# A change to a kernel

A Trainium2 kernel in Tile for eight cores. Each change is traced through the code before it is run; then its result is given, and at the end why.

## The inputs

From the reference program:

~~~python
kernel_name = 'mk_xattn_ffn_d1_seqx_r4_bf0003'
~~~

The reference program's inputs, by name, type and shape, before any split over the cores:

~~~text
x: bfloat16 [32, 112, 256]
ctx_768: bfloat16 [32, 375, 192]
L0_xattn_Wq: bfloat16 [256, 512]
L0_xattn_Wk: bfloat16 [192, 512]
L0_xattn_Wv: bfloat16 [192, 512]
L0_xattn_Wout: bfloat16 [512, 256]
L0_xattn_bout: bfloat16 [256]
L0_ffn_Wr: bfloat16 [256, 8]
L0_ffn_rb: bfloat16 [8]
L0_ffn_W1: bfloat16 [8, 256, 512]
L0_ffn_W2: bfloat16 [8, 512, 256]
L0_ffn_W3: bfloat16 [8, 256, 512]
L0_ffn_Ws1: bfloat16 [256, 512]
L0_ffn_Ws2: bfloat16 [512, 256]
L0_ffn_Ws3: bfloat16 [256, 512]
~~~

## The kernel

This version passes the check below.

~~~python
import concourse.bass as bass
import concourse.tile as tile
from concourse import mybir
from concourse import replica_groups as rg
from concourse import dve_ops
from concourse.masks import make_identity, make_upper_triangular
BF = mybir.dt.bfloat16
F32 = mybir.dt.float32
HF = mybir.dt.float16
ACT = mybir.ActivationFunctionType
ALU = mybir.AluOpType
AX = mybir.AxisListType
NB, T, D, S, C, H, DH = 4, 112, 256, 375, 192, 8, 64
J = 125
TOK = NB * T
E, HID = 8, 512
HT = 2 * T
BIG = 3.0e38
NMIN = 32
ETS = mybir.EngineType
GENG = [ETS.PE, ETS.Activation, ETS.DVE, ETS.Pool]
SHARD = ("core_a", "core_b", "hbm")
def input_shard_spec():
    return {"x": (SHARD, None, None), "ctx_768": (SHARD, None, None)}
def kernel(tc, ins, outs):
    nc = tc.nc
    x_in, ctx_in = ins["x"], ins["ctx_768"]
    out = outs[0]
    with tc.sbuf_pool(name="const", bufs=1) as cp, tc.sbuf_pool(name="work", bufs=3) as wp:
        x = cp.tile([T, NB, D], BF, name="x")
        ctx = cp.tile([J, NB, 3, C], BF, name="ctx")
        wq = cp.tile([128, 2, 512], BF, name="wq")
        wk = cp.tile([96, 2, 512], BF, name="wk")
        wv = cp.tile([96, 2, 512], BF, name="wv")
        wo = cp.tile([128, 4, D], BF, name="wo")
        cr = ctx_in[:, :, :].rearrange("b (p r) c -> p b r c", r=3)
        nc.sync.dma_start(out=ctx[:, 0:1], in_=cr[:, 0:1])
        nc.scalar.dma_start(out=x[:], in_=x_in[:, :, :].rearrange("b t d -> t b d"))
        nc.sync.dma_start(out=wk[:], in_=ins["L0_xattn_Wk"][:, :].rearrange("(k p) n -> p k n", p=96))
        nc.scalar.dma_start(out=wq[:], in_=ins["L0_xattn_Wq"][:, :].rearrange("(k p) n -> p k n", p=128))
        nc.sync.dma_start(out=wv[:], in_=ins["L0_xattn_Wv"][:, :].rearrange("(k p) n -> p k n", p=96))
        nc.sync.dma_start(out=ctx[:, 1:4], in_=cr[:, 1:4])
        bout = cp.tile([T, D], BF, name="bout")
        rb = cp.tile([T, E], BF, name="rb")
        wr = cp.tile([128, 2, E], BF, name="wr")
        nc.sync.dma_start(out=bout[:], in_=ins["L0_xattn_bout"][:].unsqueeze(0).to_broadcast([T, D]))
        nc.sync.dma_start(out=rb[:], in_=ins["L0_ffn_rb"][:].unsqueeze(0).to_broadcast([T, E]))
        nc.sync.dma_start(out=wr[:], in_=ins["L0_ffn_Wr"][:, :].rearrange("(k p) n -> p k n", p=128))
        nc.sync.dma_start(out=wo[:], in_=ins["L0_xattn_Wout"][:, :].rearrange("(k p) n -> p k n", p=128))
        ident = cp.tile([128, 128], BF, name="ident")
        w1 = cp.tile([128, 9, 2, HID], BF, name="w1")
        w3 = cp.tile([128, 9, 2, HID], BF, name="w3")
        w2 = cp.tile([128, 9, 4, D], BF, name="w2")
        nc.sync.dma_start(out=w1[:, 8], in_=ins["L0_ffn_Ws1"][:, :].rearrange("(k p) n -> p k n", p=128))
        nc.sync.dma_start(out=w3[:, 8], in_=ins["L0_ffn_Ws3"][:, :].rearrange("(k p) n -> p k n", p=128))
        nc.sync.dma_start(out=w2[:, 8], in_=ins["L0_ffn_Ws2"][:, :].rearrange("(k p) n -> p k n", p=128))
        for e in range(E):
            nc.sync.dma_start(out=w1[:, e], in_=ins["L0_ffn_W1"][e, :, :].rearrange("(k p) n -> p k n", p=128))
            nc.sync.dma_start(out=w3[:, e], in_=ins["L0_ffn_W3"][e, :, :].rearrange("(k p) n -> p k n", p=128))
            nc.sync.dma_start(out=w2[:, e], in_=ins["L0_ffn_W2"][e, :, :].rearrange("(k p) n -> p k n", p=128))
        idh = cp.tile([128, 128], HF, name="idh")
        mhalf = cp.tile([T, NB], F32, name="mhalf")
        qT = cp.tile([128, 4, TOK], HF, name="qT")
        kT = cp.tile([128, 4, NB, S], HF, name="kT")
        v = cp.tile([J, NB, 3, H, DH + 1], HF, name="v")
        ctxT = cp.tile([96, NB, 2, 3, J], BF, name="ctxT")
        xb = cp.tile([T, NB, D], F32, name="xb")
        oT = cp.tile([128, NB, 4, T], HF, name="oT")
        x1 = cp.tile([T, NB, D], F32, name="x1")
        xnT = cp.tile([128, 2, TOK], HF, name="xnT")
        x2T = cp.tile([128, 2, TOK], HF, name="x2T")
        mv = cp.tile([T, 2, NB, 2], F32, name="mv")
        rz = cp.tile([T, NB, 2, 4], F32, name="rz")
        rs = cp.tile([T, 2, NB], F32, name="rs")
        def ln_stats(src, i, b):
            st = wp.tile([T, 6], F32, name="bnst")
            nc.vector.bn_stats(out=st[:], in_=src)
            nc.vector.bn_aggr(out=mv[:, i, b, :], in_=st[:])
        def ln_rstd(i, lo, hi):
            nc.vector.tensor_scalar(out=rs[:, i, lo:hi], in0=mv[:, i, lo:hi, 1], scalar1=1e-5, scalar2=None, op0=ALU.add)
            nc.gpsimd.tensor_tensor(out=rs[:, i, lo:hi], in0=rs[:, i, lo:hi], in1=mhalf[:, 0:hi - lo], op=ALU.pow)
        def ln_apply(dst, src, i, b):
            nc.vector.tensor_scalar(out=dst, in0=src, scalar1=mv[:, i, b, 0:1], scalar2=rs[:, i, b:b + 1], op0=ALU.subtract, op1=ALU.mult)
        xn = cp.tile([T, NB, D], HF, name="xn")
        x2 = cp.tile([128, NB, D], HF, name="x2")
        yT = [cp.tile([128, 2, 704], BF, name=f"yT{i}") for i in range(2)]
        mine = cp.tile([T, NB, D], BF, name="mine")
        every = cp.tile([T, NB, 8, D], BF, name="every")
        orr = out[:, :, :].rearrange("(r b) t d -> t b r d", r=8)
        zz = cp.tile([128, 512], BF, name="zz")
        lt = cp.tile([T, T], BF, name="lt")
        ones = cp.tile([T, 128], BF, name="ones")
        iota1 = cp.tile([128, 256], BF, name="iota1")
        iota8 = cp.tile([T, E], F32, name="iota8")
        slots = cp.tile([T, 2 * HT], HF, name="slots")
        exs = [cp.tile([J, 3, 2, 4, 128], BF, name=f"ex{i}") for i in range(2)]
        class Half:
            pass
        ybuf = [cp.tile([128, 2, 256], BF, name=f"ye{i}") for i in range(5)]
        hs = []
        for i in range(2):
            q = Half()
            q.i, q.b0, q.t0 = i, 2 * i, i * HT
            q.rkm = cp.tile([128, 2, E], F32, name=f"rkm{i}")
            q.ns, q.offv = {}, {}
            q.sp = [nc.tensor.shape_register(i * E + e) for e in range(E)]
            q.sa = [nc.scalar.shape_register(i * E + e) for e in range(E)]
            q.sv = [nc.vector.shape_register(i * E + e) for e in range(E)]
            q.sw = [nc.vector.shape_register(16 + i * E + e) for e in range(E)]
            hs.append(q)
        A, B = hs
        with tc.psum_pool(name="ps", bufs=4) as pp:
            def consts():
                for t in exs:
                    nc.gpsimd.memset(t[:, :, :, :, T:128], 0.0)
                nc.gpsimd.memset(v[:, :, :, :, DH:DH + 1], 1.0)
                nc.gpsimd.tensor_tensor(out=xb[:], in0=x[:], in1=bout[:].unsqueeze(1).to_broadcast([T, NB, D]), op=ALU.add)
                nc.gpsimd.memset(x2[96:128], 0.0)
                nc.gpsimd.memset(ones[:], 1.0)
                make_upper_triangular(nc, lt[:], val=1.0, diag=False)
                nc.gpsimd.iota(iota1[:], pattern=[[1, 256]], base=1, channel_multiplier=0, allow_small_or_imprecise_dtypes=True)
                nc.gpsimd.iota(iota8[:], pattern=[[1, E]], base=0, channel_multiplier=0, allow_small_or_imprecise_dtypes=True)
                nc.gpsimd.iota(slots[:], pattern=[[1, 2 * HT]], base=0, channel_multiplier=0, allow_small_or_imprecise_dtypes=True)
                for q in hs:
                    nc.gpsimd.memset(q.rkm[:], 0.0)
                for t in ybuf:
                    nc.gpsimd.memset(t[:], 0.0)
            def load_ctx(b, eng="v"):
                pt = pp.tile([96, 2, 3, 128], BF, name="mm")
                for r in range(3):
                    for k in range(2):
                        nc.tensor.transpose(pt[:, k, r, 0:J], ctx[:, b, r, k * 96:(k + 1) * 96], ident[:J, :J])
                (nc.scalar.copy if eng == "a" else nc.vector.tensor_copy)(out=ctxT[:, b], in_=pt[:, :, :, 0:J])
            def kproj(b, m, eng):
                pk = pp.tile([128, S], F32, name="mm")
                for k in range(2):
                    nc.tensor.matmul(pk[:], wk[:, k, m * 128:(m + 1) * 128], ctxT[:, b, k].rearrange("p r j -> p (r j)"), start=k == 0, stop=k == 1)
                if eng == "a":
                    nc.scalar.copy(out=kT[:, m, b, :], in_=pk[:])
                else:
                    nc.vector.tensor_copy(out=kT[:, m, b, :], in_=pk[:])
            def vproj(b, r, eng):
                pv = pp.tile([J, 512], F32, name="mm")
                for k in range(2):
                    nc.tensor.matmul(pv[:], ctxT[:, b, k, r, :], wv[:, k, :], start=k == 0, stop=k == 1)
                src = pv[:].rearrange("p (h d) -> p h d", h=H)
                if eng == "a":
                    nc.scalar.copy(out=v[:, b, r, :, 0:DH], in_=src)
                else:
                    nc.vector.tensor_copy(out=v[:, b, r, :, 0:DH], in_=src)
            def qtrans(h):
                pt = pp.tile([128, 2, HT], HF, name="mm")
                for b in range(2):
                    for k in range(2):
                        nc.tensor.transpose(pt[:, k, b * T:(b + 1) * T], xn[:, 2 * h + b, k * 128:(k + 1) * 128], idh[:T, :T])
                nc.vector.tensor_copy(out=xnT[:, :, h * HT:(h + 1) * HT], in_=pt[:])
            def qproj(h, m, eng):
                hs_ = slice(h * HT, (h + 1) * HT)
                pq = pp.tile([128, HT], F32, name="mm")
                for k in range(2):
                    nc.tensor.matmul(pq[:], wq[:, k, m * 128:(m + 1) * 128], xnT[:, k, hs_], start=k == 0, stop=k == 1)
                (nc.scalar.copy if eng == "a" else nc.vector.tensor_copy)(out=qT[:, m, hs_], in_=pq[:])
            def scores(b, r):
                ex = exs[b % 2]
                if 1:
                    s = pp.tile([J, 2, 512], F32, name="s", bufs=2)
                    for m in range(4):
                        for g in range(2):
                            nc.tensor.matmul(s[:, g, m * T:(m + 1) * T], kT[g * 64:(g + 1) * 64, m, b, r * J:(r + 1) * J],
                                             qT[g * 64:(g + 1) * 64, m, b * T:(b + 1) * T], start=True, stop=True)
                    nc.scalar.activation(out=ex[:, r, :, :, 0:T], in_=s[:, :, 0:4 * T].rearrange("p g (m t) -> p g m t", m=4), func=ACT.Exp, scale=0.125)
            def av(b):
                ex = exs[b % 2]
                pos_[b] = []
                for g in range(2):
                    po = pp.tile([128, 4, 128], F32, name="mm")
                    for m in range(4):
                        for r in range(3):
                            nc.tensor.matmul(po[:, m, 0:DH + 1], ex[:, r, g, m, :], v[:, b, r, 2 * m + g, :], start=r == 0, stop=r == 2)
                    pos_[b].append(po)
            def norm(b):
                o = wp.tile([T, 4, 2, DH], HF, name="o", bufs=2)
                for g, po in enumerate(pos_[b]):
                    nc.vector.reciprocal(out=rz[:, b, g], in_=po[0:T, :, DH])
                for g, po in enumerate(pos_[b]):
                    nc.vector.tensor_tensor(out=o[:, :, g], in0=po[0:T, :, 0:DH], in1=rz[:, b, g].unsqueeze(2).to_broadcast([T, 4, DH]), op=ALU.mult)
                os_[b] = o
            def otrans(b, eng="v"):
                pt = pp.tile([128, 4, T], HF, name="mm")
                for m in range(4):
                    nc.tensor.transpose(pt[:, m, :], os_[b][:, m].rearrange("p g d -> p (g d)"), idh[:T, :T])
                (nc.scalar.copy if eng == "a" else nc.vector.tensor_copy)(out=oT[:, b], in_=pt[:])
            os_, pos_ = {}, {}
            def oproj(b):
                px = pp.tile([T, D], F32, name="mm")
                for m in range(4):
                    nc.tensor.matmul(px[:], oT[:, b, m, :], wo[:, m, :], start=m == 0, stop=m == 3)
                nc.vector.tensor_tensor(out=x1[:, b, :], in0=px[:], in1=xb[:, b, :], op=ALU.add)
            def stats2(b, fill=iter(())):
                st = wp.tile([T, 6], F32, name="bnst")
                nc.vector.bn_stats(out=st[:], in_=x1[:, b, :])
                next(fill, None)
                nc.vector.bn_aggr(out=mv[:, 1, b, :], in_=st[:])
                next(fill, None)
                ln_rstd(1, b, b + 1)
                for _ in fill:
                    pass
            def ln2(b):
                ln_apply(x2[0:T, b, :], x1[:, b, :], 1, b)
            def x2t(b, eng="v"):
                pt = pp.tile([128, 2, T], HF, name="mm")
                for k in range(2):
                    nc.tensor.transpose(pt[:, k, :], x2[0:T, b, k * 128:(k + 1) * 128], idh[:T, :T])
                (nc.scalar.copy if eng == "a" else nc.vector.tensor_copy)(out=x2T[:, :, b * T:(b + 1) * T], in_=pt[:])
            def ptile(shape, dt=F32):
                return pp.tile(shape, dt, name="mm")
            def safe1(q):
                z = rz[:, q.b0:q.b0 + 2].rearrange("p b g m -> p (b g m)")
                q.cok = wp.tile([T, 2, 16], BF, name="cok", bufs=1)
                nc.gpsimd.tensor_scalar(out=q.cok[:, 0], in0=z, scalar1=1e-30, scalar2=None, op0=ALU.is_ge)
                nc.gpsimd.tensor_scalar(out=q.cok[:, 1], in0=z, scalar1=1e20, scalar2=None, op0=ALU.is_le)
            def safe2(q):
                pc = ptile([1, 32])
                nc.tensor.matmul(pc[:], ones[:, 0:1], q.cok[:].rearrange("p k z -> p (k z)"), start=True, stop=True)
                q.cnt = wp.tile([1, 1], mybir.dt.int32, name="cnt")
                with nc.allow_low_precision(reason="a count up to 3584"):
                    nc.vector.tensor_reduce(out=q.cnt[:], in_=pc[:], axis=AX.X, op=ALU.add)
            def guard(q):
                _, vals = nc.values_load_multi_w_load_instructions(q.cnt[:], engines=GENG, min_val=0, max_val=32 * T,
                                                                   skip_runtime_bounds_check_because="a sum of 32 x 112 zeros and ones")
                with tc.If(vals[0] < 32 * T, preferred_fallthrough_block=False):
                    for b in (q.b0, q.b0 + 1):
                        exact(b)
                    if q.i:
                        w = wp.tile([1, 1], F32, name="f")
                        nc.scalar.activation(out=w[:], in_=x1[0:1, 0, 0:1], func=ACT.Silu)
            def exact(b):
                p, pn = (mine[:, 2 * i:2 * i + 2, :].rearrange("p b d -> p (b d)")[:, 0:S] for i in range(2))
                pT = yT[1][0:J, 0, 0:3 * T].rearrange("p (r t) -> p r t", r=3)
                of = yT[1][:, 1, 0:4 * T].rearrange("p (m t) -> p m t", m=4)
                for m in range(4):
                    for g in range(2):
                        gs = slice(g * 64, (g + 1) * 64)
                        ps = ptile([T, S])
                        nc.tensor.matmul(ps[:], qT[gs, m, b * T:(b + 1) * T], kT[gs, m, b, :], start=True, stop=True)
                        f = wp.tile([T, 4], F32, name="f")
                        nc.vector.tensor_reduce(out=f[:, 0:1], in_=ps[:], axis=AX.X, op=ALU.max)
                        nc.vector.tensor_scalar(out=f[:, 1:2], in0=f[:, 0:1], scalar1=-0.125, scalar2=None, op0=ALU.mult)
                        nc.scalar.activation(out=p, in_=ps[:], func=ACT.Exp, bias=f[:, 1:2], scale=0.125, accum_out=f[:, 2:3])
                        nc.vector.reciprocal(out=f[:, 3:4], in_=f[:, 2:3])
                        nc.vector.tensor_scalar(out=pn, in0=p, scalar1=f[:, 3:4], scalar2=None, op0=ALU.mult)
                        pt = ptile([J, 3, T], BF)
                        for r in range(3):
                            nc.tensor.transpose(pt[:, r], pn[:, r * J:(r + 1) * J], ident[:T, :T])
                        nc.scalar.copy(out=pT, in_=pt[:])
                        po = ptile([64, T])
                        for r in range(3):
                            nc.tensor.matmul(po[:], v[:, b, r, 2 * m + g, 0:DH], pT[:, r], start=r == 0, stop=r == 2)
                        nc.scalar.copy(out=of[gs, m], in_=po[:])
                px = ptile([T, D])
                for m in range(4):
                    nc.tensor.matmul(px[:], of[:, m], wo[:, m, :], start=m == 0, stop=m == 3)
                nc.vector.tensor_tensor(out=x1[:, b, :], in0=px[:], in1=xb[:, b, :], op=ALU.add)
                stats2(b)
                ln2(b)
                x2t(b)
            def route1(q):
                q.pl = ptile([T, 2, E])
                for b in range(2):
                    for k in range(2):
                        nc.tensor.matmul(q.pl[:, b, :], x2T[:, k, q.t0 + b * T:q.t0 + (b + 1) * T], wr[:, k, :], start=k == 0, stop=k == 1)
                sel = wp.tile([T, 2, E], F32, name="sel")
                lg = wp.tile([T, 2, E], F32, name="lg", bufs=1)
                yield
                nc.vector.scalar_tensor_tensor(out=sel[:], in0=q.pl[:], scalar=0.0625, in1=rb[:].unsqueeze(1).to_broadcast([T, 2, E]), op0=ALU.mult, op1=ALU.add)
                yield
                nc.scalar.copy(out=lg[:], in_=q.pl[:])
                mx = wp.tile([T, 2, 8], F32, name="mx")
                ix = wp.tile([T, 2, 8], mybir.dt.uint32, name="ix")
                yield
                for b in range(2):
                    nc.vector.max(out=mx[:, b], in_=sel[:, b])
                yield
                for b in range(2):
                    nc.vector.max_index(out=ix[:, b], in_max=mx[:, b], in_values=sel[:, b])
                yield
                idx = wp.tile([T, 2, 2], F32, name="idx")
                nc.vector.tensor_copy(out=idx[:].rearrange("p k b -> p b k"), in_=ix[:, :, 0:2])
                yield
                G = wp.tile([T, 2, 4, E], BF, name="G")
                q.G = G
                i8 = iota8[:].unsqueeze(1).to_broadcast([T, 4, E])
                ib = idx[:].rearrange("p k b -> p (k b)").unsqueeze(2).to_broadcast([T, 4, E])
                nc.vector.tensor_tensor(out=G[:, 0], in0=i8, in1=ib, op=ALU.is_equal)
                nc.vector.tensor_tensor(out=G[:, 1], in0=i8, in1=ib, op=ALU.is_gt)
                yield
                q.M = wp.tile([T, 2, 2, E], BF, name="M")
                nc.vector.tensor_tensor(out=q.M[:], in0=G[:, :, 0:2], in1=G[:, :, 2:4], op=ALU.add)
                df = wp.tile([T, 2, E], F32, name="df")
                t2 = wp.tile([T, 2, E], F32, name="t2")
                dl = q.dl = wp.tile([T, 2], F32, name="dl")
                nc.vector.tensor_tensor(out=df[:], in0=G[:, 0, 0:2], in1=G[:, 0, 2:4], op=ALU.subtract)
                yield
                nc.vector.tensor_tensor(out=t2[:], in0=df[:], in1=lg[:], op=ALU.mult)
                yield
                nc.vector.tensor_reduce(out=dl[:], in_=t2[:], axis=AX.X, op=ALU.add)
            def route2(q):
                M = q.M
                rk = ptile([128, 4, 2 * E])
                q.rk = rk
                cn = rk[:, 2, :].rearrange("p (s e) -> p s e", s=2)
                for b in range(2):
                    nc.tensor.matmul(cn, ones[:], M[:, :, b, :], start=b == 0, stop=b == 1)
                nc.tensor.matmul(rk[0:T, 0, 0:E], lt[:], M[:, 0, 0, :], start=True, stop=True)
                nc.tensor.matmul(rk[0:T, 0, E:2 * E], lt[:], M[:, 0, 1, :], start=True, stop=False)
                nc.tensor.matmul(rk[0:T, 0, E:2 * E], ones[:, 0:T], M[:, 0, 0, :], start=False, stop=True)
                yield
                ci = wp.tile([1, 2, E], mybir.dt.int32, name="ci")
                nc.vector.tensor_scalar(out=ci[:, 0], in0=rk[0:1, 2, 0:E], scalar1=float(NMIN), scalar2=None, op0=ALU.max)
                nc.vector.tensor_copy(out=ci[:, 1], in_=rk[0:1, 2, E:2 * E])
                q.ci = ci
                yield
                nc.vector.scalar_tensor_tensor(out=q.rkm[0:T], in0=rk[0:T, 0, :].rearrange("p (b e) -> p b e", b=2), scalar=1.0, in1=M[:, 0], op0=ALU.add, op1=ALU.mult)
                q.pos = wp.tile([T, 2, E], F32, name="pos")
                offc = wp.tile([T, E], F32, name="offc")
                nc.vector.tensor_copy(out=offc[:], in_=rk[0:T, 2, E:2 * E])
                yield
                nc.vector.tensor_tensor(out=q.pos[:], in0=rk[0:T, 0, :].rearrange("p (b e) -> p b e", b=2), in1=offc[:].unsqueeze(1).to_broadcast([T, 2, E]), op=ALU.add)
            def route3(q):
                th = wp.tile([T, 2], F32, name="th")
                nc.scalar.activation(out=th[:], in_=q.dl[:], func=ACT.Tanh, scale=0.03125)
                q.w = wp.tile([T, 2, 2], F32, name="w")
                for k, sg in ((0, 1.0), (1, -1.0)):
                    nc.gpsimd.tensor_scalar(out=q.w[:, k], in0=th[:], scalar1=sg, scalar2=1.0, op0=ALU.mult, op1=ALU.add)
            def late_regs(q):
                _, v4 = nc.values_load_multi_w_load_instructions(q.ci[:, 1, 4:8], engines=[ETS.DVE], min_val=0, max_val=2 * HT,
                                                                 skip_runtime_bounds_check_because="a prefix sum of counts of 448 slots")
                q.offv = {4 + i: v4[i] for i in range(1, 4)}
            def regs(q, engs):
                why = "a count of tokens, at least NMIN, or a prefix sum of counts of 448 slots"
                for e in engs:
                    if e == ETS.Pool:
                        _, q.off = nc.values_load_multi_w_load_instructions(q.ci[:, 1], engines=[e], min_val=0, max_val=2 * HT, skip_runtime_bounds_check_because=why)
                    else:
                        _, q.ns[e] = nc.values_load_multi_w_load_instructions(q.ci[:, 0], engines=[e], min_val=NMIN, max_val=HT, skip_runtime_bounds_check_because=why)
            def shapes(q, h, engs):
                r = slice(h, h + 4)
                for e in engs:
                    ns = q.ns[e][r]
                    if e == ETS.PE:
                        nc.tensor.move_shape(q.sp[r], [[(1, n)] for n in ns])
                    elif e == ETS.DVE:
                        nc.vector.move_shape(q.sv[r], [[(1, n)] for n in ns])
                        nc.vector.move_shape(q.sw[r], [[(1, n), (256, 2)] for n in ns])
                    else:
                        nc.scalar.move_shape(q.sa[r], [[(1, n), (256, 2)] for n in ns])
            def places(q):
                pk = wp.tile([T, 2, 2, E], F32, name="pk")
                nc.vector.tensor_tensor(out=pk[:], in0=q.G[:, 0].rearrange("p (k b) e -> p k b e", k=2),
                                        in1=q.pos[:].unsqueeze(1).to_broadcast([T, 2, 2, E]), op=ALU.mult)
                pkr = wp.tile([T, 2, 2], F32, name="pkr")
                nc.vector.tensor_reduce(out=pkr[:].rearrange("p k b -> p (k b)"), in_=pk[:].rearrange("p k b e -> p (k b) e"), axis=AX.X, op=ALU.add)
                yield
                oh = wp.tile([T, 2, 2, 2 * HT], HF, name="oh", bufs=2)
                q.PT = wp.tile([T, 4, HT], HF, name="PT", bufs=2)
                for b in range(2):
                    for k in range(2):
                        nc.vector.tensor_scalar(out=oh[:, b, k], in0=slots[:], scalar1=pkr[:, k, b:b + 1], scalar2=q.w[:, k, b:b + 1], op0=ALU.is_equal, op1=ALU.mult)
                        yield
                for h in range(2):
                    pr = ptile([T, 2, HT])
                    for c in range(2):
                        for b in range(2):
                            for k in range(2):
                                nc.tensor.matmul(pr[:, c, b * T:(b + 1) * T], oh[:, b, k, (2 * h + c) * T:(2 * h + c + 1) * T], idh[0:T, 0:T], start=k == 0, stop=k == 1)
                    (nc.vector.tensor_copy if q.i else nc.scalar.copy)(out=q.PT[:, 2 * h:2 * h + 2], in_=pr[:, :, :])
                    yield
            def shared_up(q, pr, defer=False, pool=False):
                if pr == 0:
                    q.hTs = wp.tile([128, 4, 256], BF, name="hTs", bufs=2)
                hT = q.hTs
                if 1:
                    pt = pp.tile([128, 2, 2, 256], F32, name="s", bufs=2)
                    for i, w in ((0, w3), (1, w1)):
                        for j in range(2):
                            m = pr * 2 + j
                            for k in range(2):
                                nc.tensor.matmul(pt[:, i, j, 0:HT], w[:, 8, k, m * 128:(m + 1) * 128], x2T[:, k, q.t0:q.t0 + HT], start=k == 0, stop=k == 1)
                    sl = wp.tile([128, 2, 256], BF, name="sl")
                    nc.scalar.activation(out=sl[:, :, 0:HT], in_=pt[:, 0, :, 0:HT], func=ACT.Silu)
                    if pool:
                        up_ = yT[q.i][:].bitcast(F32)
                        nc.scalar.copy(out=up_[:, :, 0:HT], in_=pt[:, 1, :, 0:HT])
                        nc.gpsimd.tensor_tensor(out=hT[:, pr * 2:pr * 2 + 2, 0:HT], in0=up_[:, :, 0:HT], in1=sl[:, :, 0:HT], op=ALU.mult)
                        return
                    mul = lambda: nc.vector.tensor_tensor(out=hT[:, pr * 2:pr * 2 + 2, 0:HT], in0=pt[:, 1, :, 0:HT], in1=sl[:, :, 0:HT], op=ALU.mult)
                    return mul if defer else mul()
            def shared_down(q, b):
                hT = q.hTs
                if 1:
                    py = ptile([T, D])
                    for m in range(4):
                        nc.tensor.matmul(py[:], hT[:, m, b * T:(b + 1) * T], w2[:, 8, m, :], start=m == 0, stop=m == 3)
                    nc.vector.tensor_tensor(out=x1[:, q.b0 + b, :], in0=py[:], in1=x1[:, q.b0 + b, :], op=ALU.add)
            st = {}
            def pick(q, e):
                sv = q.sv[e]
                P = wp.tile([128, 2, 256], BF, name="P", bufs=4)
                st[q.i, e] = P
                for b in range(2):
                    nc.vector.tensor_scalar(out=P[:, b, 0:HT].shape_from_register(sv), in0=iota1[:, 0:HT].shape_from_register(sv),
                                            scalar1=q.rkm[:, b, e:e + 1], scalar2=None, op0=ALU.is_equal)
            def gather(q, e):
                sp, sa = q.sp[e], q.sa[e]
                P = st[q.i, e]
                g = ptile([128, 2, 256])
                for c in range(2):
                    for b in range(2):
                        nc.tensor.matmul(g[:, c, 0:HT].shape_from_register(sp), x2[:, q.b0 + b, c * 128:(c + 1) * 128], P[:, b, 0:HT].shape_from_register(sp),
                                         start=b == 0, stop=b == 1)
                xg = wp.tile([128, 2, 256], BF, name="xg", bufs=5)
                nc.scalar.activation(out=xg[:, :, 0:HT].shape_from_register(sa), in_=g[:, :, 0:HT].shape_from_register(sa), func=ACT.Copy)
                st[q.i, e] = [xg, None]
            def up(q, e, pr):
                sp, sa, sw = q.sp[e], q.sa[e], q.sw[e]
                xg = st[q.i, e][0]
                if pr == 0:
                    st[q.i, e][1] = wp.tile([128, 4, 256], BF, name="hT", bufs=4)
                hT = st[q.i, e][1]
                pt = pp.tile([128, 2, 2, 256], F32, name="s", bufs=2)
                for i, w in ((0, w3), (1, w1)):
                    for j in range(2):
                        m = pr * 2 + j
                        for k in range(2):
                            nc.tensor.matmul(pt[:, i, j, 0:HT].shape_from_register(sp), w[:, e, k, m * 128:(m + 1) * 128],
                                             xg[:, k, 0:HT].shape_from_register(sp), start=k == 0, stop=k == 1)
                sl = wp.tile([128, 2, 256], BF, name="sl")
                nc.scalar.activation(out=sl[:, :, 0:HT].shape_from_register(sa), in_=pt[:, 0, :, 0:HT].shape_from_register(sa), func=ACT.Silu)
                nc.vector.custom_op(dve_ops.TENSOR_MUL_SAT, out=hT[:, pr * 2:pr * 2 + 2, 0:HT].shape_from_register(sw), in0=pt[:, 1, :, 0:HT].shape_from_register(sw),
                                    in1=sl[:, :, 0:HT].shape_from_register(sw), s0=BIG, s1=-BIG)
            def down(q, e):
                sp, sv = q.sp[e], q.sv[e]
                xg, hT = st.pop((q.i, e))
                y = ptile([128, 2, 256])
                for c in range(2):
                    for m in range(4):
                        nc.tensor.matmul(y[:, c, 0:HT].shape_from_register(sp), w2[:, e, m, c * 128:(c + 1) * 128], hT[:, m, 0:HT].shape_from_register(sp),
                                         start=m == 0, stop=m == 3)
                ye = ybuf[(q.i * E + e) % len(ybuf)]
                if q.i and e < 5:
                    nc.vector.tensor_copy(out=ye[:, :, 0:HT].shape_from_register(q.sw[e]), in_=y[:, :, 0:HT].shape_from_register(q.sw[e]))
                else:
                    nc.scalar.activation(out=ye[:, :, 0:HT].shape_from_register(q.sa[e]), in_=y[:, :, 0:HT].shape_from_register(q.sa[e]), func=ACT.Copy)
                if e in q.offv:
                    nc.vector.tensor_copy(out=yT[q.i][:, :, bass.ds(q.offv[e], HT)], in_=ye[:, :, 0:HT])
                else:
                    nc.gpsimd.tensor_copy(out=yT[q.i][:, :, bass.ds(q.off[e], HT)], in_=ye[:, :, 0:HT])
            def combine(q, cc):
                ys = wp.tile([T, 4, D], BF, name="ys", bufs=1)
                for h in range(2):
                    pt = None if q.i else ptile([T, 2, D], BF)
                    for c in range(2 * h, 2 * h + 2):
                        if q.i:
                            pt = pp.tile([T, 1, D], BF, name="s", bufs=2) if h else ptile([T, 1, D], BF)
                        for k in range(2):
                            nc.tensor.transpose(pt[:, 0 if q.i else c % 2, k * 128:(k + 1) * 128], yT[q.i][:, k, c * T:(c + 1) * T], ident[:])
                        if q.i:
                            (nc.vector.tensor_copy if c % 2 else nc.scalar.copy)(out=ys[:, c], in_=pt[:, 0])
                    if not q.i:
                        (nc.vector.tensor_copy if h else nc.scalar.copy)(out=ys[:, 2 * h:2 * h + 2], in_=pt[:])
                    yield
                for b in range(2):
                    py = ptile([T, D])
                    for c in range(4):
                        nc.tensor.matmul(py[:], q.PT[:, c, b * T:(b + 1) * T], ys[:, c, :], start=c == 0, stop=c == 3)
                    bb = q.b0 + b
                    nc.vector.scalar_tensor_tensor(out=mine[:, bb], in0=py[:], scalar=0.5, in1=x1[:, bb, :], op0=ALU.mult, op1=ALU.add)
                    yield
            def send(cc, bs, queues):
                n = 4
                for arm in tc.SwitchCoreId([ETS.Pool] + list(dict.fromkeys(e for e, _ in queues))):
                    rank = arm.logical % 8
                    pas = [rg.PhysicalAddress.from_phys(rg.logical_to_physical_core_id(arm.logical - rank + r, arm.node_id_4), node_id=arm.node_id_4) for r in range(8)]
                    masks = [rg.get_dma_mask_from_physical(p.phys, pas[0].phys) for p in pas]
                    for b in bs:
                        cc.remote_dma(every[:, b, rank], mine[:, b], remote_sem=cc.sems[2 * b + rank // n], pid=pas[0].pnc, routing_id=pas[0].rid, dma_engine_mask=masks[rank])
                    if rank == 0:
                        for g, (_, queue) in enumerate(queues):
                            for b in bs:
                                rs_ = slice(n * g, n * g + n)
                                cc.wait_inc(cc.sems[2 * b + g], sum(bin(m).count("1") for m in masks[rs_]), acquire=[every[:, b, rs_]])
                                queue.dma_start(out=orr[:, b, rs_], in_=every[:, b, rs_])
            def warm(n, cols=512, tag="mm"):
                pd = pp.tile([128, 512] if tag == "mm" else [128, 1024], F32, name=tag, bufs=4 if tag == "mm" else 2)
                for _ in range(n):
                    nc.tensor.matmul(pd[:, 0:cols], zz[:, 0:128], zz[:, 0:cols], start=True, stop=True)
            def attention():
                make_identity(nc, ident[:])
                nc.gpsimd.memset(mhalf[:], -0.5)
                nc.vector.memset(zz[:], 0.0)
                nc.vector.tensor_copy(out=idh[:], in_=ident[:])
                warm(5)
                load_ctx(0)
                warm(2)
                for b in range(2):
                    ln_stats(x[:, b, :], 0, b)
                ln_rstd(0, 0, 2)
                for m in range(4):
                    kproj(0, m, "a")
                ln_stats(x[:, 2, :], 0, 2)
                for b in range(2):
                    ln_apply(xn[:, b, :], x[:, b, :], 0, b)
                vproj(0, 0, "a")
                qtrans(0)
                ln_stats(x[:, 3, :], 0, 3)
                ln_rstd(0, 2, NB)
                consts()
                vproj(0, 1, "a")
                for m in range(4):
                    qproj(0, m, "a" if m % 2 else "v")
                load_ctx(1)
                scores(0, 0)
                scores(0, 1)
                vproj(0, 2, "v")
                for b in range(2, NB):
                    ln_apply(xn[:, b, :], x[:, b, :], 0, b)
                ra = route1(A)
                def ra1(k):
                    for _ in range(k):
                        next(ra, None)
                for b in range(3):
                    kproj(b + 1, 0, "v")
                    if b == 2:
                        safe2(A)
                    if b:
                        ln2(b - 1)
                    kproj(b + 1, 1, "a")
                    if b == 0:
                        scores(0, 2)
                    kproj(b + 1, 2, "v")
                    if b == 2:
                        av(b)
                        norm(b)
                        x2t(b - 1, "a")
                        kproj(b + 1, 3, "a")
                        guard(A)
                        ra1(2)
                        otrans(b)
                        ra1(1)
                    else:
                        kproj(b + 1, 3, "a")
                    if b == 1:
                        av(b)
                        norm(b)
                        x2t(b - 1, "a")
                    if b < 2:
                        load_ctx(b + 2)
                    if b == 0:
                        qtrans(1)
                        av(0)
                        norm(0)
                    scores(b + 1, 0)
                    scores(b + 1, 1)
                    if b == 0:
                        qproj(1, 0, "v")
                    if b == 1:
                        otrans(b)
                    vproj(b + 1, 0, "v" if b else "a")
                    if b == 2:
                        ra1(3)
                    if b == 0:
                        otrans(b)
                    if b == 1:
                        safe1(A)
                    if b == 0:
                        qproj(1, 1, "v")
                    vproj(b + 1, 1, "a")
                    if b == 2:
                        ra1(2)
                    oproj(b)
                    if b == 0:
                        qproj(1, 2, "v")
                    if b == 2:
                        vproj(b + 1, 2, "a")
                        scores(b + 1, 2)
                        rank = route2(A)
                        next(rank)
                        stats2(b, rank)
                        regs(A, [ETS.DVE, ETS.Pool])
                        shapes(A, 0, [ETS.DVE])
                        A.rest = ra
                    else:
                        stats2(b)
                        vproj(b + 1, 2, "a")
                        scores(b + 1, 2)
                    if b == 0:
                        qproj(1, 3, "v")
            def ffn(cc):
                rb_ = route1(B)
                def rb1(k):
                    for _ in range(k):
                        next(rb_, None)
                tw = wp.tile([1, 1], F32, name="f")
                nc.scalar.activation(out=tw[:], in_=x1[0:1, 0, 0:1], func=ACT.Silu)
                regs(A, [ETS.Activation])
                shapes(A, 0, [ETS.Activation])
                mul0 = shared_up(A, 0, True)
                av(3)
                norm(3)
                shared_up(A, 1, pool=True)
                regs(A, [ETS.PE])
                shapes(A, 0, [ETS.PE])
                pick(A, 0)
                ln2(2)
                otrans(3)
                gather(A, 0)
                x2t(2, "a")
                safe1(B)
                pick(A, 1)
                mul0()
                oproj(3)
                gather(A, 1)
                stats2(3, A.rest)
                pick(A, 2)
                shapes(A, 4, [ETS.DVE, ETS.Activation, ETS.PE])
                items = [(A, 0), (A, 1), (A, 2), (B, -1)] + [(A, e) for e in range(3, E)] + [(B, e) for e in range(E)]
                n = len(items)
                pa, pb, ca, cb = places(A), places(B), combine(A, cc), combine(B, cc)
                def go_up(i, pr):
                    if i < n:
                        q, e = items[i]
                        shared_up(q, pr, pool=pr == 1) if e < 0 else up(q, e, pr)
                def go_pick(i):
                    if i < n and items[i][1] >= 0:
                        pick(*items[i])
                def go_gather(i):
                    if i < n and items[i][1] >= 0:
                        gather(*items[i])
                def go_down(i):
                    if i >= 0:
                        q, e = items[i]
                        if e < 0:
                            shared_down(q, 0)
                        else:
                            down(q, e)
                def nx(g, k=1):
                    return lambda: [next(g, None) for _ in range(k)]
                AL = [ETS.DVE, ETS.Activation, ETS.PE]
                mid = {2: [nx(rb_, 2)]}
                pre = {0: [lambda: shared_down(A, 0), lambda: ln2(3), lambda: safe2(B)], 1: [lambda: x2t(3, "v"), lambda: route3(A)], 2: [nx(rb_, 5)], 3: [nx(rb_, 9)],
                       4: [lambda: [None for _ in route2(B)]], 5: [nx(pa)], 6: [nx(pa)], 7: [nx(pa)], 8: [nx(pa), lambda: shapes(B, 4, AL)], 9: [nx(pa), nx(pb)],
                       10: [nx(pa), nx(pb)], 11: [nx(pa), nx(pb)], 12: [nx(pb)], 13: [nx(pb)], 15: [nx(pb)], 16: [nx(pb)]}
                post = {0: [lambda: shared_down(A, 1)], 1: [lambda: guard(B)],
                        4: [lambda: regs(B, AL + [ETS.Pool]), lambda: route3(B)], 5: [lambda: shapes(B, 0, AL)], 6: [lambda: shared_down(B, 1)],
                        11: [nx(ca)], 12: [nx(ca)], 13: [nx(ca)], 14: [nx(ca, 2), lambda: send(cc, (0, 1), [(ETS.SP, nc.sync)] * 2), lambda: late_regs(B)]}
                def run(table, i):
                    for f in table.get(i, ()):
                        f()
                for i in range(n + 2):
                    go_up(i, 0)
                    go_pick(i + 3)
                    run(mid, i)
                    go_up(i, 1)
                    if i:
                        go_gather(i + 2)
                    run(pre, i)
                    if not i:
                        go_gather(i + 2)
                    go_down(i - 2)
                    run(post, i)
                warm(2)
                for _ in cb:
                    pass
            with tc.collective(replica_groups=[list(range(8))], shared_outs=[every[:]], sems=2 * NB) as cc:
                with tc.manual_schedule(engines={ETS.PE, ETS.Activation, ETS.DVE, ETS.Pool}):
                    attention()
                    ffn(cc)
                send(cc, (2, 3), [(ETS.SP, nc.sync), (ETS.Activation, nc.scalar)])
~~~

## The check

Each version is built for the chip and then run in the instruction-level simulator with its race detector on. The run must end, and the outputs must be finite and agree with the reference within bounds. A version can fail by a data race, a semaphore race, a deadlock, NaN or inf, wrong values, a read of memory that it has not written, or a refusal by the build. The simulator fills memory that was never written with NaN and refuses most reads of bytes that still belong to an earlier tile. Tile gives a tile its slot at its first write; tiles of one tag take their slots in the order in which the code first writes them, while other ready work may be reordered; a deadlock over slots is found when the kernel is built.

## Change 1, to the kernel above

~~~diff
--- before.py
+++ after.py
@@ -30,16 +30,25 @@
         x = cp.tile([T, NB, D], BF, name="x")
         ctx = cp.tile([J, NB, 3, C], BF, name="ctx")
         wq = cp.tile([128, 2, 512], BF, name="wq")
-        wk = cp.tile([96, 2, 512], BF, name="wk")
-        wv = cp.tile([96, 2, 512], BF, name="wv")
+        wk = cp.tile([128, 512], BF, name="wk")
+        wk2 = cp.tile([128, 512], BF, name="wk2")
+        wv = cp.tile([128, 512], BF, name="wv")
+        wv2 = cp.tile([128, 512], BF, name="wv2")
         wo = cp.tile([128, 4, D], BF, name="wo")
         cr = ctx_in[:, :, :].rearrange("b (p r) c -> p b r c", r=3)
         nc.sync.dma_start(out=ctx[:, 0:1], in_=cr[:, 0:1])
-        nc.scalar.dma_start(out=x[:], in_=x_in[:, :, :].rearrange("b t d -> t b d"))
-        nc.sync.dma_start(out=wk[:], in_=ins["L0_xattn_Wk"][:, :].rearrange("(k p) n -> p k n", p=96))
+        xr = x_in[:, :, :].rearrange("b t d -> t b d")
+        def twice(queue, dst, w):
+            queue.dma_start(out=dst[:].rearrange("(g p) n -> g p n", g=2), in_=w[128:C, :].unsqueeze(0).to_broadcast([2, 64, 512]))
+        nc.scalar.dma_start(out=x[:, 0:2], in_=xr[:, 0:2])
+        nc.sync.dma_start(out=wk[:], in_=ins["L0_xattn_Wk"][0:128, :])
+        twice(nc.scalar, wk2, ins["L0_xattn_Wk"])
+        nc.sync.dma_start(out=wv[:], in_=ins["L0_xattn_Wv"][0:128, :])
+        twice(nc.sync, wv2, ins["L0_xattn_Wv"])
         nc.scalar.dma_start(out=wq[:], in_=ins["L0_xattn_Wq"][:, :].rearrange("(k p) n -> p k n", p=128))
-        nc.sync.dma_start(out=wv[:], in_=ins["L0_xattn_Wv"][:, :].rearrange("(k p) n -> p k n", p=96))
-        nc.sync.dma_start(out=ctx[:, 1:4], in_=cr[:, 1:4])
+        nc.sync.dma_start(out=ctx[:, 1:2], in_=cr[:, 1:2])
+        nc.scalar.dma_start(out=x[:, 2:4], in_=xr[:, 2:4])
+        nc.sync.dma_start(out=ctx[:, 2:4], in_=cr[:, 2:4])
         bout = cp.tile([T, D], BF, name="bout")
         rb = cp.tile([T, E], BF, name="rb")
         wr = cp.tile([128, 2, E], BF, name="wr")
@@ -63,7 +72,7 @@
         qT = cp.tile([128, 4, TOK], HF, name="qT")
         kT = cp.tile([128, 4, NB, S], HF, name="kT")
         v = cp.tile([J, NB, 3, H, DH + 1], HF, name="v")
-        ctxT = cp.tile([96, NB, 2, 3, J], BF, name="ctxT")
+        ctxT = cp.tile([128, NB, 2, 3, J], BF, name="ctxT")
         xb = cp.tile([T, NB, D], F32, name="xb")
         oT = cp.tile([128, NB, 4, T], HF, name="oT")
         x1 = cp.tile([T, NB, D], F32, name="x1")
@@ -125,29 +134,62 @@
                     nc.gpsimd.memset(q.rkm[:], 0.0)
                 for t in ybuf:
                     nc.gpsimd.memset(t[:], 0.0)
+                for b in range(2, NB):
+                    dup_ctx(b, nc.gpsimd)
             def load_ctx(b, eng="v"):
-                pt = pp.tile([96, 2, 3, 128], BF, name="mm")
+                pt = pp.tile([128, 2, 3, 128], BF, name="mm")
                 for r in range(3):
-                    for k in range(2):
-                        nc.tensor.transpose(pt[:, k, r, 0:J], ctx[:, b, r, k * 96:(k + 1) * 96], ident[:J, :J])
-                (nc.scalar.copy if eng == "a" else nc.vector.tensor_copy)(out=ctxT[:, b], in_=pt[:, :, :, 0:J])
-            def kproj(b, m, eng):
-                pk = pp.tile([128, S], F32, name="mm")
-                for k in range(2):
-                    nc.tensor.matmul(pk[:], wk[:, k, m * 128:(m + 1) * 128], ctxT[:, b, k].rearrange("p r j -> p (r j)"), start=k == 0, stop=k == 1)
-                if eng == "a":
-                    nc.scalar.copy(out=kT[:, m, b, :], in_=pk[:])
+                    nc.tensor.transpose(pt[:, 0, r, 0:J], ctx[:, b, r, 0:128], ident[:J, :J])
+                for r in range(3):
+                    nc.tensor.transpose(pt[:, 1, r, 0:J], ctxd(b)[:, r], ident[:J, :J])
+                evac(eng, ctxT[:, b], pt[:, :, :, 0:J])
+            def evac(eng, out, in_):
+                (nc.scalar.copy if eng == "a" else nc.vector.tensor_copy)(out=out, in_=in_)
+            def ctxd(b):
+                return yT[b % 2][0:J, 0, 0:384].rearrange("p (r c) -> p r c", r=3)
+            def dup_ctx(b, eng):
+                eng.tensor_copy(out=ctxd(b).rearrange("p r (g c) -> p r g c", g=2), in_=ctx[:, b, :, 128:C].unsqueeze(2).to_broadcast([J, 3, 2, 64]))
+            def kbanks(b):
+                banks[b, 0] = [pp.tile([128, S], F32, name="mm") for _ in range(4)]
+            def vbanks(b, tag="mm"):
+                if tag == "mm":
+                    banks[b, 1] = [pp.tile([J, 512], F32, name="mm") for _ in range(4)]
                 else:
-                    nc.vector.tensor_copy(out=kT[:, m, b, :], in_=pk[:])
-            def vproj(b, r, eng):
-                pv = pp.tile([J, 512], F32, name="mm")
-                for k in range(2):
-                    nc.tensor.matmul(pv[:], ctxT[:, b, k, r, :], wv[:, k, :], start=k == 0, stop=k == 1)
-                src = pv[:].rearrange("p (h d) -> p h d", h=H)
-                if eng == "a":
-                    nc.scalar.copy(out=v[:, b, r, :, 0:DH], in_=src)
-                else:
-                    nc.vector.tensor_copy(out=v[:, b, r, :, 0:DH], in_=src)
+                    banks[b, 1] = [t[:, g] for t in [pp.tile([J, 2, 512], F32, name="s", bufs=2) for _ in range(2)] for g in range(2)]
+            def k128(b, m, eng=None):
+                first = eng is None
+                nc.tensor.matmul(banks[b, 0][m][:, 0:S], wk[:, m * 128:(m + 1) * 128], ctxT[:, b, 0].rearrange("p r j -> p (r j)"), start=first, stop=not first)
+                if eng:
+                    evac(eng, kT[:, m, b, :], banks[b, 0][m][:, 0:S])
+            def k64(b, engs=None):
+                first = engs is None
+                for i in range(2):
+                    for g in range(2):
+                        m, gs = 2 * i + g, slice(g * 64, (g + 1) * 64)
+                        nc.tensor.matmul(banks[b, 0][m][:, 0:S], wk2[gs, m * 128:(m + 1) * 128], ctxT[gs, b, 1].rearrange("p r j -> p (r j)"), start=first, stop=not first)
+                    for m in (2 * i, 2 * i + 1):
+                        if engs:
+                            evac(engs[m], kT[:, m, b, :], banks[b, 0][m][:, 0:S])
+            def vpart(i):
+                return (i, 0, 512) if i < 2 else (2, (i - 2) * 256, 256)
+            def vevac(b, i, eng):
+                r, c0, n = vpart(i)
+                evac(eng, v[:, b, r, c0 // DH:(c0 + n) // DH, 0:DH], banks[b, 1][i][:, 0:n].rearrange("p (h d) -> p h d", d=DH))
+            def v128(b, i, eng=None):
+                r, c0, n = vpart(i)
+                first = eng is None
+                nc.tensor.matmul(banks[b, 1][i][:, 0:n], ctxT[:, b, 0, r, :], wv[:, c0:c0 + n], start=first, stop=not first)
+                if eng:
+                    vevac(b, i, eng)
+            def v64(b, engs=None):
+                first = engs is None
+                for i in range(4):
+                    r, c0, n = vpart(i)
+                    gs = slice((i % 2) * 64, (i % 2) * 64 + 64)
+                    nc.tensor.matmul(banks[b, 1][i][:, 0:n], ctxT[gs, b, 1, r, :], wv2[gs, c0:c0 + n], start=first, stop=not first)
+                if engs:
+                    for i in range(4):
+                        vevac(b, i, engs[i])
             def qtrans(h):
                 pt = pp.tile([128, 2, HT], HF, name="mm")
                 for b in range(2):
@@ -190,7 +232,7 @@
                 for m in range(4):
                     nc.tensor.transpose(pt[:, m, :], os_[b][:, m].rearrange("p g d -> p (g d)"), idh[:T, :T])
                 (nc.scalar.copy if eng == "a" else nc.vector.tensor_copy)(out=oT[:, b], in_=pt[:])
-            os_, pos_ = {}, {}
+            os_, pos_, banks = {}, {}, {}
             def oproj(b):
                 px = pp.tile([T, D], F32, name="mm")
                 for m in range(4):
@@ -500,89 +542,86 @@
                 nc.vector.memset(zz[:], 0.0)
                 nc.vector.tensor_copy(out=idh[:], in_=ident[:])
                 warm(5)
+                dup_ctx(0, nc.vector)
                 load_ctx(0)
                 warm(2)
                 for b in range(2):
                     ln_stats(x[:, b, :], 0, b)
                 ln_rstd(0, 0, 2)
+                dup_ctx(1, nc.gpsimd)
+                kbanks(0)
+                vbanks(0, "s")
                 for m in range(4):
-                    kproj(0, m, "a")
-                ln_stats(x[:, 2, :], 0, 2)
+                    k128(0, m)
+                for i in range(4):
+                    v128(0, i)
+                k64(0, "aaaa")
+                v64(0, "avvv")
                 for b in range(2):
                     ln_apply(xn[:, b, :], x[:, b, :], 0, b)
-                vproj(0, 0, "a")
                 qtrans(0)
-                ln_stats(x[:, 3, :], 0, 3)
+                for b in range(2, NB):
+                    ln_stats(x[:, b, :], 0, b)
                 ln_rstd(0, 2, NB)
                 consts()
-                vproj(0, 1, "a")
+                load_ctx(1)
                 for m in range(4):
                     qproj(0, m, "a" if m % 2 else "v")
-                load_ctx(1)
                 scores(0, 0)
                 scores(0, 1)
-                vproj(0, 2, "v")
                 for b in range(2, NB):
                     ln_apply(xn[:, b, :], x[:, b, :], 0, b)
                 ra = route1(A)
                 def ra1(k):
                     for _ in range(k):
                         next(ra, None)
+                scores(0, 2)
+                kbanks(1)
+                k64(1)
                 for b in range(3):
-                    kproj(b + 1, 0, "v")
+                    n = b + 1
                     if b == 2:
                         safe2(A)
+                    for m in range(4):
+                        k128(n, m, "va"[m % 2])
+                        if m == 0 and b:
+                            ln2(b - 1)
+                    av(b)
+                    norm(b)
                     if b:
-                        ln2(b - 1)
-                    kproj(b + 1, 1, "a")
-                    if b == 0:
-                        scores(0, 2)
-                    kproj(b + 1, 2, "v")
+                        x2t(b - 1, "a")
                     if b == 2:
-                        av(b)
-                        norm(b)
-                        x2t(b - 1, "a")
-                        kproj(b + 1, 3, "a")
                         guard(A)
                         ra1(2)
                         otrans(b)
                         ra1(1)
-                    else:
-                        kproj(b + 1, 3, "a")
-                    if b == 1:
-                        av(b)
-                        norm(b)
-                        x2t(b - 1, "a")
                     if b < 2:
                         load_ctx(b + 2)
                     if b == 0:
                         qtrans(1)
-                        av(0)
-                        norm(0)
-                    scores(b + 1, 0)
-                    scores(b + 1, 1)
-                    if b == 0:
-                        qproj(1, 0, "v")
-                    if b == 1:
-                        otrans(b)
-                    vproj(b + 1, 0, "v" if b else "a")
+                    scores(n, 0)
+                    scores(n, 1)
+                    vbanks(n)
+                    v64(n)
+                    v128(n, 0, "v")
+                    v128(n, 1, "a")
+                    v128(n, 2, "v")
+                    v128(n, 3, "a")
                     if b == 2:
-                        ra1(3)
-                    if b == 0:
+                        ra1(5)
+                    else:
                         otrans(b)
                     if b == 1:
                         safe1(A)
                     if b == 0:
+                        qproj(1, 0, "v")
                         qproj(1, 1, "v")
-                    vproj(b + 1, 1, "a")
-                    if b == 2:
-                        ra1(2)
                     oproj(b)
                     if b == 0:
                         qproj(1, 2, "v")
+                        qproj(1, 3, "v")
                     if b == 2:
-                        vproj(b + 1, 2, "a")
-                        scores(b + 1, 2)
+                        scores(n, 2)
                         rank = route2(A)
                         next(rank)
                         stats2(b, rank)
@@ -591,10 +630,9 @@
                         A.rest = ra
                     else:
                         stats2(b)
-                        vproj(b + 1, 2, "a")
-                        scores(b + 1, 2)
-                    if b == 0:
-                        qproj(1, 3, "v")
+                        scores(n, 2)
+                        kbanks(n + 1)
+                        k64(n + 1)
             def ffn(cc):
                 rb_ = route1(B)
                 def rb1(k):
~~~

### Trace

1. The diff, hunk by hunk.
 - Weights: `wk`, `wv` become [128, 512]. New `wk2`, `wv2` [128, 512] are loaded by `twice` through a split view. `x` and `ctx` loads are cut into parts.
 - `ctxT` grows from 96 to 128 partitions, same bytes per partition.
 - `consts` gains `dup_ctx(b, nc.gpsimd)` for b = 2, 3.
 - `load_ctx`, `kproj`, `vproj` become `load_ctx`/`evac`/`ctxd`/`dup_ctx`, `kbanks`/`vbanks`, `k128`/`k64`, `v128`/`v64`. They touch PSUM tags "mm" (4 slots) and "s" (2 slots of two banks), and `yT` as scratch.
 - `banks` is a new dict.
 - `attention` is reordered: K banks for batch n+1 are opened by `k64` at the end of trip n-1 and closed by `k128` in the next trip.
 - Collective semaphores, `send` and `ffn` are unchanged.

2. Contraction split. Is C = 192 covered once? `wk` holds rows 0:128 and `ctx[:, b, r, 0:128]` is transposed to `ctxT[:, b, 0]`. `wk2` is meant to hold rows 128:192 in both halves, and `ctxd` holds columns 128:192 twice, so `ctxT[gs, b, 1]` carries them on partitions 0:64 and 64:128. Each m uses exactly one half: m = 0, 2 the lower, m = 1, 3 the upper. The sum is 128 + 64 = 192, each channel once. The arithmetic closes.

3. Accumulation flags. For batch 0, `k128(0, m)` has `first` True, so start; `k64(0, "aaaa")` has start False, stop True. For later batches `k64(n)` starts and `k128(n, m, eng)` stops. Each m has its own "mm" tile, hence its own bank, and both matmuls write all 128 outputs, so no other group's start clears its bits. For V, `banks[0, 1]` is four separate banks taken from two "s" tiles; parts 2 and 3 (r = 2, columns 0:256 and 256:512) have a bank each. Closed.

4. Row tiles. The Trainium skill's PSUM page says two TensorE writes from different row tiles must not meet in one bank. `k64` issues g = 0 to bank m = 0, g = 1 to bank 1, g = 0 to bank 2, g = 1 to bank 3; neighbours go to different banks. `v64` alternates likewise over i. Closed.

5. The view in `twice`: `dst[:].rearrange("(g p) n -> g p n", g=2)`. Dim 0 steps 64 partitions and dim 1 steps one. The Trainium skill's DMA page warns that an SBUF-side pattern whose non-leading dim steps whole partitions mis-addresses on the chip. This destination is uniform over 128 partitions, so it could be folded back to a single dim; whether the builder does that is not printed. It stays an open risk, not a settled failure.

6. Scratch `yT`. `ctxd(b)` is `yT[b % 2][0:J, 0, 0:384]`, so batches 0 and 2 share `yT[0]`, and 1 and 3 share `yT[1]`. The code order is `dup_ctx(0)`, `load_ctx(0)`, `dup_ctx(1, nc.gpsimd)`, ..., `consts()`, `load_ctx(1)`. Inside `consts`, b = 2 rewrites `yT[0]`; `load_ctx(0)` was its last reader, so that is fine. Then b = 3 rewrites `yT[1]`. Was batch 1's copy read by then? No: `load_ctx(1)` comes after `consts()`. Dependencies follow code order, so the transposes of `load_ctx(1)` wait for `dup_ctx(3)` and read batch 3's channels 128:192. K and V of batch 1 are then built from a mixture. This is an ordered overwrite, not a race, and it gives finite wrong values if the run gets that far.

7. PSUM slots, tag "mm", 4 slots. Prologue: `kbanks(0)` takes four and `vbanks(0, "s")` takes both "s" slots; `k64(0, "aaaa")` and `v64(0, "avvv")` evacuate all of them before `qtrans(0)` and `scores(0, 0)` need slots. Closed. Then `kbanks(1)` and `k64(1)` write four "mm" tiles, so all four slots belong to open K groups.

8. Trip b = 0: n = 1; no `safe2`; `k128(1, m, ...)` for m = 0..3 closes and evacuates each bank, with no other "mm" tile between. `av(0)` takes two slots and `norm(0)` reads them; `load_ctx(2)` and `qtrans(1)` follow. `vbanks(1)`, `v64(1)` take four, and the four `v128` calls release them; only "s" is used by `scores`. `otrans`, `qproj`, `oproj` take one at a time. At the end, `kbanks(2)`, `k64(2)` hold all four again.

9. Trip b = 1: n = 2; `k128(2, 0, "v")`, then `ln2(0)`, which uses no PSUM, then `k128(2, 1..3)`. Closed. At the end `kbanks(n + 1)`, `k64(n + 1)` run with n = 2: four "mm" tiles for batch 3 are first written, with start True and no evacuation, since `engs` is None.

10. Trip b = 2 begins with `if b == 2: safe2(A)`, ahead of the `k128` loop. `safe2` does `pc = ptile([1, 32])`, which is `pp.tile(shape, dt, name="mm")`, and its matmul writes it. That is a fifth live "mm" tile against `bufs=4`. Which slot can become free? The four occupants are `banks[3, 0][0..3]`. Each is last read by `evac` inside `k128(3, m, ...)`, and that evacuation needs the `k128(3, m)` matmul.

11. Could PE run `k128(3, 0)` before the matmul of `pc`? The whole of `attention()` stands in `tc.manual_schedule(engines={ETS.PE, ...})`, whose name and the hand-interleaved code under it indicate that PE keeps written order. In that order the `pc` matmul is ahead of `k128(3, 0)`. It waits for a slot whose release depends on a later PE instruction. The cycle is: `pc` matmul → release of `banks[3, 0][0]` → `evac` → `k128(3, 0)` → `pc` matmul. The code of `manual_schedule` is not printed; if PE could be reordered, `k128(3, 0)` would be ready and the cycle would dissolve.

12. Did the old code avoid it? There `kproj` for batch 3 came in part before `safe2`, but each `kproj` opened and evacuated its one tile by itself, so no "mm" tile stayed open across `safe2`. The new early `k64(3)` is what fills all slots.

13. Later places. In b = 2, `av(2)` needs two slots after four evacuations. `guard(A)` runs `exact` with no K group open. `ra1(2)` opens `q.pl`, `otrans(2)` takes one slot, and `ra1(1)` copies `lg` and releases `q.pl` before `vbanks(3)`. The last trip opens no further K banks, as the `else` branch is skipped. No other overcommitment is found.

14. Weighing. Two faults stand. The slot cycle at `safe2(A)` in trip b = 2 would be met at build, before anything runs, given fixed PE order. The overwrite of `yT[1]` by `dup_ctx(3)` ahead of `load_ctx(1)` is certain in code order but shows only in final values. The view in `twice` remains a lesser risk. The forecast is a deadlock over the four "mm" slots, with wrong values as the fallback if the scheduler were free to move PE work.

Verdict before the run: it deadlocks (chance of passing: 4 in 100).

### Result

The version deadlocked.

~~~text
concourse.bass_interp.DeadlockException: Deadlock detected!
Tile mm_631 (needed by I-632, InstMatmult from kernel.py::266) is waiting for a slot of tag 'mm' (without tag= or offset=, a tile's tag is its name) of pool 'ps' (bufs=4); all of that tag's slots are held by mm_623, mm_624, mm_625, mm_626.
If the tiles on a line above must be live at the same time, raise bufs= for their tag or give some of them another tag.
Core 0, ins I-634, InstTensorReduce from kernel.py::269 deadlocked waiting for instruction I-632, InstMatmult from kernel.py::266 to complete in instruction I-634
Core 0, ins I-635, InstMatmult from kernel.py::161 deadlocked waiting for instruction I-632, InstMatmult from kernel.py::266 to start in instruction I-635
Core 0, ins I-636, InstTensorCopy from kernel.py::147 deadlocked waiting for instruction I-635, InstMatmult from kernel.py::161 to complete in instruction I-636
Core 0, ins I-636, InstTensorCopy from kernel.py::147 deadlocked waiting for instruction I-634, InstTensorReduce from kernel.py::269 to start in instruction I-636
Core 0, ins I-637, InstTensorScalarPtr from kernel.py::92 deadlocked waiting for instruction I-636, InstTensorCopy from kernel.py::147 to start in instruction I-637
Core 0, ins I-638, InstMatmult from kernel.py::161 deadlocked waiting for instruction I-635, InstMatmult from kernel.py::161 to start in instruction I-638
Core 0, ins I-639, InstTensorCopy from kernel.py::147 deadlocked waiting for instruction I-638, InstMatmult from kernel.py::161 to complete in instruction I-639
Core 0, ins I-640, InstMatmult from kernel.py::161 deadlocked waiting for instruction I-638, InstMatmult from kernel.py::161 to start in instruction I-640
Core 0, ins I-641, InstTensorCopy from kernel.py::147 deadlocked waiting for instruction I-637, InstTensorScala
~~~

## Trying a fix

Steps 10 and 11: `mm_631` is `pc` of `safe2(A)`, `mm_623` to `mm_626` are `banks[3, 0]`, and I-635 is the first `k128(3, m)` behind I-632. The check must follow those closings. Step 6's `yT[1]` overwrite can be cured by putting `load_ctx(1)` ahead of `consts()`.

~~~diff
--- before.py
+++ after.py
@@ -564,6 +564,6 @@
                     ln_stats(x[:, b, :], 0, b)
                 ln_rstd(0, 2, NB)
+                load_ctx(1)
                 consts()
-                load_ctx(1)
                 for m in range(4):
                     qproj(0, m, "a" if m % 2 else "v")
@@ -581,10 +581,10 @@
                 for b in range(3):
                     n = b + 1
-                    if b == 2:
-                        safe2(A)
                     for m in range(4):
                         k128(n, m, "va"[m % 2])
                         if m == 0 and b:
                             ln2(b - 1)
+                    if b == 2:
+                        safe2(A)
                     av(b)
                     norm(b)
~~~

All four K banks are closed and copied out before `pc` asks for a slot, and `safe2(A)` still precedes `guard(A)`. `dup_ctx(3)` now waits for the transposes of batch 1; `consts()` gives PE nothing, so PE order stays. No new tile or byte is added. The partition view in `twice` has not been run to the end and remains the main risk. Chance of passing: 80 in 100.

The patched version read memory that it had not written, or went out of bounds.

~~~text
concourse.bass_interp.WorkerFailure: Worker process crashed during simulation: 1 (exit code 1), 2 (exit code 1), 3 (exit code 1), 4 (exit code 1), 5 (exit code 1), 6 (exit code 1), 7 (exit code 1), 8 (exit code 1)
Worker 1 raised ValueError: wk2_104: access pattern [[32768, 2], [1, 32768]] at element offset 0, with 2-byte elements, spans bytes [0, 65536) of each partition, counted from the tensor's first byte there, but the tensor's bytes there are [0, 1024). On trn2 a run past the end does not wrap into the next partition: it lands on whatever is allocated after the tensor in the same one. Keep the access inside the tensor, or allocate one tensor that covers the whole range
(The other workers' errors are in this exception's `raised`, and on stderr.)
~~~

### A second try, on top of the first

The deadlock is gone and the build is passed; step 5's risk, which that fault hid, now shows. The message names `wk2_104` with pattern [[32768, 2], [1, 32768]]. `twice` views `dst` as "(g p) n -> g p n" with g=2: g steps 64 partitions of 512 elements, which is 32768, and p and n melt into one run of 64 x 512 = 32768 elements. Only dim 0 selects partitions, so that run stays in one partition: 32768 x 2 = 65536 bytes, against a row of 512 x 2 = 1024. `wv2` goes through the same helper. The Trainium skill's DMA page gives this rule and advises separate DMAs. A repair can write each half with the 64 partitions in dim 0, so that `twice` issues one DMA per half; mending the helper cures both tiles.

~~~diff
--- before.py
+++ after.py
@@ -40,5 +40,6 @@
         xr = x_in[:, :, :].rearrange("b t d -> t b d")
         def twice(queue, dst, w):
-            queue.dma_start(out=dst[:].rearrange("(g p) n -> g p n", g=2), in_=w[128:C, :].unsqueeze(0).to_broadcast([2, 64, 512]))
+            for g in range(2):
+                queue.dma_start(out=dst[g * 64:(g + 1) * 64, :], in_=w[128:C, :])
         nc.scalar.dma_start(out=x[:, 0:2], in_=xr[:, 0:2])
         nc.sync.dma_start(out=wk[:], in_=ins["L0_xattn_Wk"][0:128, :])
~~~

Each DMA now writes 64 partitions of 1024 bytes, inside its tile, from the 64 rows 128:192, and both halves are covered, so `k64` and `v64` read only written weights. Two more DMAs are issued, with no new tile. Wrong values could still surface, though the trace finds the sums and flags sound. Chance of passing: 85 in 100.

The patched version passed the check.

The run confirms that moving `safe2(A)`, swapping `load_ctx(1)` with `consts()` and splitting `twice` pass together; the patched version was not run on a chip. The swap was never tested alone. The patch cures the faults and gives up the one-DMA form of the `wk2` and `wv2` loads. "The check must follow those closings" is too strong: one slot suffices, so `safe2(A)` could also stand after `k128(3, 0, "v")`.

## Why change 1 failed

The deciding rule, a tile waits for a free slot of its tag while PE keeps written order, comes from the message and the code. Before the change `safe2(A)` stood between `kproj` calls, each evacuating its own tile, so no open group filled the tag.

The second run adds the rule for the view in `twice`: on the SBUF side of a DMA only dim 0 selects partitions, and later dims run on inside that partition's row. It comes from that run's message. Before the change `wk` and `wv` were loaded with their partitions in dim 0 alone.

On a chip. The build stops while the instructions are being ordered, so no program exists and nothing reaches a chip.

The trace in hindsight. Steps 9 to 11 decided the deadlock. Step 11 rested on an unprinted `manual_schedule`; the first message settles that PE order holds.

Step 5 left the split view as an open risk and step 14 called it lesser; it stopped the next run, so it was a real fault beside the two that step 14 counts. Step 14's fallback of wrong values was off too: without the deadlock, the simulator would have refused the write of `wk2` before any value was compared. Step 6's overwrite follows from the code, but no run showed it, because the patch that freed the slots also put `load_ctx(1)` ahead of `consts()`. The patched version mends all three places.

To carry over. When a change opens accumulation groups early and leaves them unevacuated, count the tag's live tiles at each later first write, helpers such as `safe2` included, up to the instruction that releases the last of those groups' slots in fixed engine order. Then check every new SBUF-side DMA view: its partitions have to stand in dim 0 alone, unless it is a destination walked through a DGE shape register.
